# A change to a kernel

A Trainium2 kernel in raw Bass. Each change is traced through the code before it is run; then its result is given, and at the end why.

## The inputs

From the reference program:

~~~python
kernel_name = 'mk_flamingo_gated_d1_seqx_r4_e0b8fb'
~~~

The reference program's inputs, by name, type and shape:

~~~text
x: float32 [8, 512, 512]
ctx_2048: float32 [8, 1601, 512]
mask_BxS2_bk0: bool [8, 1601]
g_xattn: float32 [1]
g_ffn: float32 [1]
L0_ffn_w_gate: float32 [2048, 512]
L0_ffn_w_up: float32 [2048, 512]
L0_ffn_w_down: float32 [512, 2048]
~~~

## The kernel

This version passes the check below. Parts that the changes do not touch are left out, as marked.

~~~python
from contextlib import ExitStack
import concourse.bass as bass
from concourse import mybir
F32 = mybir.dt.float32
F32R = mybir.dt.float32r
BF16 = mybir.dt.bfloat16
I32 = mybir.dt.int32
U8 = mybir.dt.uint8
ALU = mybir.AluOpType
ACT = mybir.ActivationFunctionType
AX = mybir.AxisListType
NB = 8
NT = 4
T = NB * NT
D = 512
DC = D // 128
M = 1601
NS = 13
HEAD = M - 12 * 128
I = 2048
EPS = 1e-5
SCALE = float(D) ** -0.5
NEG = 1e30
MAGIC = 12582912.0
GUESS = 1597463007.0
RING = 16
KR = 4
NW = 6
class Sem:
    def __init__(self, h):
        self.h, self.n = h, 0
class Queues:
    def __init__(self, names):
        self.q = {n: [] for n in names}
        self.open = {n: [] for n in names}
        self.live = {}
    def op(self, eng, fn, waits=(), inc=None, by=1):
        def run(e):
            for s, v in waits:
                if v > 0:
                    e.wait_ge(s.h, v)
            ins = fn(e)
            if inc is not None:
                ins.then_inc(inc.h, by)
        self.q[eng].append(run)
        if inc is not None:
            inc.n += by
    def plain(self, eng, fn):
        self.q[eng].append(fn)
    def begin(self, eng, j):
        def run(e):
            cm = e.If(self.live[eng] > j)
            cm.__enter__()
            self.open[eng].append(cm)
        self.q[eng].append(run)
    def other(self, eng, body):
        def close(e):
            self.open[eng].pop().__exit__(None, None, None)
            cm = e.Else()
            cm.__enter__()
            self.open[eng].append(cm)
        def end(e):
            self.open[eng].pop().__exit__(None, None, None)
        self.q[eng].append(close)
        body()
        self.q[eng].append(end)
def flamingo(nc, x, ctxt, mask, gx, gf, wg_d, wu_d, wd_d, ident_d, lower_d, slots_d, rows_d, out):
# ... lines 68 to 70 left out
    with ExitStack() as ctx:
        def sb(name, shape, dt):
            return ctx.enter_context(nc.sbuf_tensor(name, shape, dt))
        def sem(name):
            return Sem(ctx.enter_context(nc.semaphore(name)))
# ... lines 76 to 78 left out
        S = sb("S", [128, NS, 512], F32)
        kr = sb("kr", [128, KR, D], F32)
# ... lines 81 to 86 left out
        dg = sb("dg", [128, NT, 128], F32)
        xa = sb("xa", [128, D], F32)
# ... lines 89 to 94 left out
        ident = sb("ident", [128, 128], F32)
        ones = sb("ones", [128, 128], F32)
# ... lines 97 to 109 left out
        bmx = sb("bmx", [128, NT], F32)
# ... lines 111 to 129 left out
        hi = sb("hi", [128, T], F32)
        hf = sb("hf", [128, T], F32)
        magic = sb("magic", [128, 2], F32)
        P = ctx.enter_context(nc.psum_tensor("P", [128, 8, 512], F32))
        with ExitStack() as part:
            stw = part.enter_context(nc.sbuf_tensor("stw", [128, 2, 2048], F32))
            junk = part.enter_context(nc.sbuf_tensor("junk", [128, 2048], BF16))
        with ExitStack() as part:
            wd = part.enter_context(nc.sbuf_tensor("wd", [128, 16, D], BF16))
            hqT = part.enter_context(nc.sbuf_tensor("hqT", [128, 2, 16, 128], BF16))
        xTh, xTl = xT[:, 0], xT[:, 1]
        kTh = kh[:, :, :].rearrange("p r (c n) -> p r c n", c=DC)
        kTl = kl[:, :, :].rearrange("p r (c n) -> p r c n", c=DC)
        Sf = S[:, :, :].rearrange("p a b -> p (a b)")
        E = Sf[:, 0:NB * NS * NS].rearrange("p (b j c) -> p b j c", b=NB, j=NS)
        EM = Sf[:, 1536:1536 + NB * NS * NS].rearrange("p (b j c) -> p b j c", b=NB, j=NS)
        ER = Sf[0:1, 3072:3072 + NB * NS * NS].rearrange("p (b j c) -> p b j c", b=NB, j=NS)
# ... lines 147 to 151 left out
        mS = Sf[:, 5280:5384]
        O = [0, 2, 1, 3]
        ST, TB, SUM, DB = [5, 7], 6, 7, 6
        QT, KTB = [4, 5], [4, 3]
        c_in, c_mk0, c_mk, c_g = sem("c_in"), sem("c_mk0"), sem("c_mk"), sem("c_g")
        c_one = sem("c_one")
        c_v, c_pe = sem("c_v"), sem("c_pe")
        c_tab, c_tg = sem("c_tab"), sem("c_tg")
        s_x = [sem(f"s_x{b}") for b in range(NB)]
        s_wl = [sem(f"s_wl{c}") for c in range(NW)]
        s_ab, s_ws, s_wa, s_wq, s_vw = (sem(n) for n in ("s_ab", "s_ws", "s_wa", "s_wq", "s_vw"))
        s_wt = [[sem(f"s_wt{m}{r}") for r in range(2)] for m in range(3)]
        s_st_, s_pn, s_rs = sem("s_st_"), sem("s_pn"), sem("s_rs")
        s_xn = sem("s_xn")
        s_kt, s_h, s_l = sem("s_kt"), sem("s_h"), sem("s_l")
        s_k1 = [sem(f"s_k1_{j}") for j in range(NS)]
        s_k2 = [sem(f"s_k2_{j}") for j in range(NS)]
        s_qk, s_ss, s_tt, s_mx = (sem(n) for n in ("s_qk", "s_ss", "s_tt", "s_mx"))
        s_bx, s_dg, s_bm = sem("s_bx"), sem("s_dg"), sem("s_bm")
        s_kc, s_kn, s_sub, s_ex, s_pc, s_p, s_pv = (
            sem(n) for n in ("s_kc", "s_kn", "s_sub", "s_ex", "s_pc", "s_p", "s_pv"))
        s_fi, s_fin = sem("s_fi"), sem("s_fin")
        b_v, b_xn, b_xi, b_xr, b_xq = (sem(n) for n in ("b_v", "b_xn", "b_xi", "b_xr", "b_xq"))
        b_xt = [sem(f"b_xt{i}") for i in range(2)]
        b_g, b_u, b_sg, b_hh, b_hp, b_hm, b_hr, b_hq = (
            sem(n) for n in ("b_g", "b_u", "b_sg", "b_hh", "b_hp", "b_hm", "b_hr", "b_hq"))
        b_ht = [sem(f"b_ht{i}") for i in range(2)]
        b_d, b_y = sem("b_d"), sem("b_y")
        s_out = [sem(f"s_out{b}") for b in range(NB)]
        Q = Queues(["sp", "act", "dve", "pe", "pool"])
        op = Q.op
        def tile(i):
            return xr[:, i % RING, :]
        def load_x(b):
            waits = [(s_wq, 10)] if b == 2 else [(s_wq, 11)] if b == 3 else [(s_out[b - 4], 16 * NT)] if b >= 4 else []
            s = NT * b % RING
            op("sp", lambda e: e.dma_start(xr[:, s:s + NT, :], x_t[b]), waits=waits, inc=s_x[b], by=16)
        op("sp", lambda e: e.dma_start(ident[:, :], ident_d), inc=c_in, by=16)
        load_x(0)
# ... lines 191 to 195 left out
        def stage(k):
            return places[k % NW]
        def load_chunk(k):
            m, c = divmod(k, 4)
            dst = stage(k)
            if m < 2:
                w = (wg_d, wu_d)[m][512 * c:512 * c + 512, :].rearrange("(t p) d -> p t d", p=128)
                dst = dst.rearrange("p (t d) -> p t d", t=4)
            else:
                w = wd_d[128 * c:128 * c + 128, :]
            op("sp", lambda e: e.dma_start(dst, w), waits=[(s_wq, k - NW + 1)], inc=s_wl[k % NW], by=16)
        for k in range(NW):
            load_chunk(k)
# ... lines 209 to 221 left out
        def tables():
            def dv(fn, waits=()):
                op("dve", fn, waits=list(waits) + [(c_v, c_v.n)], inc=c_v)
# ... lines 225 to 227 left out
            op("pe", lambda e: e.transpose(P[:, TB, 0:104], mkf[:, :], ident[0:104, 0:104]),
               waits=[(c_v, 3), (c_in, 64)], inc=c_pe)
            op("pe", lambda e: e.matmul(P[:, 5, 0:208], fb, lower[:, :], start=True, stop=True), inc=c_pe)
            op("pe", lambda e: e.matmul(P[:, 7, 0:2], ones[0:1, :], g2[:, :], start=True, stop=True),
               waits=[(c_g, 32)], inc=c_pe)
            op("act", lambda e: e.activation(tg[:, :], P[:, 7, 0:2], ACT.Tanh), waits=[(c_pe, 3)], inc=c_tg)
            op("act", lambda e: e.activation(onesr[:, :], ones[:, 0:2], ACT.Copy), waits=[(c_one, 1)], inc=c_tg)
            dv(lambda e: e.tensor_copy(mT[:, :, 0:12], P[:, TB, 0:96].rearrange("p (b c) -> p b c", b=NB)), [(c_pe, 1)])
            dv(lambda e: e.tensor_copy(mT[:, :, 12], P[:, TB, 96:104]))
# ... lines 237 to 257 left out
            op("dve", lambda e: e.tensor_copy(rI[:, :], rS[:, :]), waits=[(c_v, c_v.n)], inc=c_tab)
        def load_live(eng, b):
            def run(e):
                e.wait_ge(c_tab.h, 1)
                Q.live[eng] = e.value_load(nI[0:1, b:b + 1], min_val=0, max_val=NS)
            Q.plain(eng, run)
        def fill(eng, sems, count):
            def run(e):
                e.drain().then_inc(sems[0].h, count)
                for s in sems[1:]:
                    e.sem_inc(s.h, count)
            Q.plain(eng, run)
        def stats_tile(i, ready):
            op("dve", lambda e: e.bn_stats(bst[:, i % NT, :], tile(i)),
               waits=ready + ([(s_st_, s_st_.n)] if i % NT == 0 else []), inc=s_st_)
        def stats_end(r, used):
# ... lines 274 to 276 left out
            done = s_st_.n
            def pn(fn, waits=None, inc=None):
                op("pool", fn, waits=[(s_pn, s_pn.n)] if waits is None else waits, inc=inc or s_pn)
            v, y, a = nw[:, 0, :], nw[:, 1, :], nw[:, 2, :]
            pn(lambda e: e.tensor_scalar(v, mv[:, r, :, 1], EPS, None, ALU.add), [(s_st_, done), (s_rs, s_rs.n)] + used)
# ... lines 282 to 293 left out
        ln1, ln2 = {}, {}
        def stats1(b, t):
            stats_tile(NT * b + t, [(s_x[b], 16)])
            if t == NT - 1:
                ln1[b] = stats_end(0, [(s_xn, s_xn.n)])
        def stats2(b, t):
            stats_tile(NT * b + t, [(s_fin, NT * b + t + 1)])
            if t == NT - 1:
                ln2[b] = stats_end(1 + b % 2, [(b_xn, NT * (b - 1))])
        def weight_abs(k):
            op("act", lambda e: e.activation(junk[:, :], stage(k), ACT.Abs, accum_out=wacc[:, k:k + 1]),
               waits=[(s_wl[k % NW], 16 * (k // NW + 1)), (s_ab, s_ab.n)], inc=s_ab)
        def weight_scale(m):
            op("dve", lambda e: e.tensor_reduce(wsum[:, m:m + 1], wacc[:, 4 * m:4 * m + 4], AX.X, ALU.add),
               waits=[(s_ab, 4 * m + 4)], inc=s_ws)
            op("pool", lambda e: e.partition_all_reduce(wtot[:, m:m + 1], wsum[:, m:m + 1], 128,
                                                        bass.bass_isa.ReduceOp.add),
               waits=[(s_ws, m + 1)], inc=s_wa)
        def weight_thresholds(m):
            op("dve", lambda e: e.tensor_scalar(ws[:, m:m + 1], wtot[:, m:m + 1], 2.0 ** -20, EPS, ALU.mult, ALU.add),
               waits=[(s_wa, m + 1)], inc=s_vw)
            op("dve", lambda e: e.tensor_scalar(thr[:, m, 0:1], ws[:, m:m + 1], 0.5, None, ALU.mult),
               waits=[(s_vw, s_vw.n)], inc=s_vw)
            op("dve", lambda e: e.tensor_scalar(thr[:, m, 1:2], ws[:, m:m + 1], -0.5, None, ALU.mult), inc=s_vw)
            if m < 2:
                op("dve", lambda e: e.tensor_scalar(cw[:, m:m + 1], ws[:, m:m + 1], -1.0, None, ALU.mult), inc=s_vw)
            else:
                op("dve", lambda e: e.tensor_scalar(cw[:, m:m + 1], ws[:, m:m + 1], tg[:, 1:2], -1.0, ALU.mult, ALU.mult),
                   waits=[(c_tg, 1)], inc=s_vw)
        def turned(k):
            m, c = divmod(k, 4)
            return s_wt[m][c % 2], 16 * (c // 2 + 1)
        def all_turned(m):
            return [turned(4 * m + 2), turned(4 * m + 3)]
        def weight_quant(k):
            m, c = divmod(k, 4)
            w = wqn[:, k % 2, :]
            op("dve", lambda e: e.tensor_scalar(w, stage(k), thr[:, m, 0:1], None, ALU.is_gt),
               waits=[(s_vw, s_vw.n)] + ([turned(k - 2)] if k >= 2 else []), inc=s_vw)
            op("dve", lambda e: e.scalar_tensor_tensor(w, stage(k), thr[:, m, 1:2], w, ALU.is_lt, ALU.subtract),
               waits=[(s_vw, s_vw.n)], inc=s_wq)
            if m < 2:
                dst = (wg, wu)[m][:, 4 * c:4 * c + 4].rearrange("p t c i -> p (t c) i")
            else:
                dst = wd[:, :, 128 * c:128 * c + 128]
            op("sp", lambda e: e.dma_start_transpose(dst, w), waits=[(s_wq, k + 1)], inc=turned(k)[0], by=16)
            if k + NW < 12:
                load_chunk(k + NW)
        def split_transposed(src, bank, waits_pe, dst_h, dst_l, waits_act):
            def tr(e):
                for c in range(DC):
                    ins = e.transpose(P[:, bank, 128 * c:128 * c + 128], src[:, 128 * c:128 * c + 128], ident[:, :])
                return ins
            ps = P[:, bank, :].rearrange("p (c n) -> p c n", c=DC)
            op("pe", tr, waits=waits_pe, inc=s_kt)
            op("act", lambda e: e.activation(dst_h, ps, ACT.Copy), waits=[(s_kt, s_kt.n)] + waits_act, inc=s_h)
            op("dve", lambda e: e.tensor_tensor(dst_l, ps, dst_h.bitcast(F32), ALU.subtract),
               waits=[(s_h, s_h.n)], inc=s_l)
        def query(b, t):
            op("act", lambda e: e.activation(xa[:, :], tile(NT * b + t), ACT.Identity, bias=nb[:, 0, t:t + 1],
                                             scale=rst[:, 0, t:t + 1]),
               waits=[(s_rs, ln1[b]), (s_kt, s_kt.n)], inc=s_xn)
            split_transposed(xa[:, :], QT[t % 2], [(s_xn, s_xn.n), (s_l, s_l.n - 1 if t else s_l.n), (s_ss, NS * b),
                                                   (c_in, 64)],
                             xTh[:, :, 128 * t:128 * t + 128], xTl[:, :, 128 * t:128 * t + 128], [(s_qk, NS * b)])
        def fill_loads(sems, b, j):
            def run(e):
                for s in sems[j:]:
                    if b:
                        e.wait_ge(s.h, 16 * b)
                    e.sem_inc(s.h, 16)
            Q.plain("sp", run)
        def load_rows(b, j, waits, s):
            def run(e):
                e.wait_ge(c_tab.h, 1)
                for w, v in waits:
                    if v > 0:
                        e.wait_ge(w.h, v)
                row = e.value_load(rI[0:1, NS * b + j:NS * b + j + 1], min_val=0, max_val=NB * M - 128)
                e.dma_start(kr[:, j % KR, :], ctx_rows[bass.ds(row, 128), :]).then_inc(s.h, 16)
            Q.plain("sp", run)
        def nest(engines, body, tail):
            for j in range(1, NS):
                for e_ in engines:
                    Q.begin(e_, j)
                body(j)
            for e_ in engines:
                tail(e_, NS)
            for j in range(NS - 1, 0, -1):
                for e_ in engines:
                    Q.other(e_, lambda: tail(e_, j))
        def scores(b):
            n0 = NS * b
            at = {}
            def split(j):
                if j == 0:
                    at["k"] = s_kt.n
                base = at["k"]
                load_rows(b, j, [(s_kt, base + j - KR + 1) if j >= KR else (s_kn, n0)], s_k1[j])
                waits = [(s_k1[j], 16 * (b + 1)), (c_in, 64), (s_l, base + max(j - 1, 0))]
                if j == 1:
                    waits.append((b_hh, b_hh.n))
                split_transposed(kr[:, j % KR, :], KTB[j % 2], waits, kTh[:, j % 2], kTl[:, j % 2],
                                 [(s_qk, n0 + j - 1) if j >= 2 else (s_pv, n0)])
            def qk(j):
                base = at["k"]
                def run(e):
                    k = 0
                    for c in range(DC):
                        for kk, xx in ((kTh, xTh), (kTh, xTl), (kTl, xTh)):
                            ins = e.matmul(P[:, ST[j % 2], :], kk[:, j % 2, c, :], xx[:, c, :],
                                           start=(k == 0), stop=(k == 3 * DC - 1))
                            k += 1
                    return ins
                op("pe", run, waits=[(s_l, base + j + 1), (s_ss, n0 + max(j - 1, 0)), (s_fi, s_fi.n)], inc=s_qk)
            def store(j):
                op("act", lambda e: e.activation(S[:, j, :], P[:, ST[j % 2], :], ACT.Identity,
                                                 bias=bias[:, n0 + j:n0 + j + 1], scale=SCALE),
                   waits=[(s_qk, n0 + j + 1), (s_p, n0), (c_tab, 1)], inc=s_ss)
            def tr(j):
                def run(e):
                    for t in range(NT):
                        ins = e.transpose(P[:, TB, 128 * t:128 * t + 128], S[:, j, 128 * t:128 * t + 128], ident[:, :])
                    return ins
                op("pe", run, waits=[(s_ss, n0 + j + 1), (s_mx, n0 + j), (s_sub, n0), (b_y, b_d.n)], inc=s_tt)
            def peak(j):
                op("dve", lambda e: e.tensor_reduce(mx[:, b, :, j], P[:, TB, :].rearrange("p (t m) -> p t m", t=NT),
                                                    AX.X, ALU.max),
                   waits=[(s_tt, n0 + j + 1), (c_one, 2)], inc=s_mx)
            def tail(eng, j):
                if eng == "pe":
                    qk(j - 1)
                    if j >= 2:
                        tr(j - 2)
                    tr(j - 1)
                    sems = [s_kt, s_qk, s_tt]
                elif eng == "act":
                    store(j - 1)
                    sems = [s_h, s_ss]
                elif eng == "dve":
                    if j >= 2:
                        peak(j - 2)
                    peak(j - 1)
                    sems = [s_l, s_mx]
                else:
                    if j < NS:
                        fill_loads(s_k1, b, j)
                    return
                if j < NS:
                    fill(eng, sems, NS - j)
            def body(j):
                split(j)
                qk(j - 1)
                store(j - 1)
                if j >= 2:
                    tr(j - 2)
                    peak(j - 2)
            def first():
                split(0)
            def others():
                engines = ("sp", "pe", "act", "dve")
                for e_ in engines:
                    load_live(e_, b)
                nest(engines, body, tail)
                s_kt.n = s_h.n = s_l.n = at["k"] + NS
                for s in (s_qk, s_ss, s_tt, s_mx):
                    s.n = n0 + NS
            return first, others
        def peaks(b):
            op("dve", lambda e: e.tensor_reduce(bmx[:, :], mx[:, b, :, :], AX.X, ALU.max),
               waits=[(s_mx, NS * (b + 1))], inc=s_bx)
            for t in range(NT):
                op("dve", lambda e, t=t: e.tensor_scalar(dg[:, t, :], ident[:, :], bmx[:, t:t + 1], None, ALU.mult),
                   waits=[(s_bx, b + 1), (s_bm, b)] if t == 0 else [], inc=s_dg)
        def peaks_spread(b):
            op("pe", lambda e: e.matmul(P[:, TB, :], ones[:, :], dg[:, :, :].rearrange("p t n -> p (t n)"),
                                        start=True, stop=True),
               waits=[(s_dg, NT * (b + 1)), (c_one, 1), (b_y, b_d.n)], inc=s_bm)
        def values(b):
            n0 = NS * b
            seen = s_kt.n
            def keys(j):
                load_rows(b, j, [(s_kn, n0 + j - KR + 1) if j >= KR else (s_kt, seen)], s_k2[j])
                op("act", lambda e: e.activation(kh[:, j % 2, :], kr[:, j % KR, :], ACT.Copy),
                   waits=[(s_k2[j], 16 * (b + 1)), (s_pv, n0 + j - 1) if j >= 2 else (s_qk, n0 + NS)], inc=s_kc)
                op("pool", lambda e: e.tensor_tensor(kl[:, j % 2, :], kr[:, j % KR, :], kh[:, j % 2, :].bitcast(F32),
                                                     ALU.subtract),
                   waits=[(s_kc, n0 + j + 1)], inc=s_kn)
            def sub(j):
                op("dve", lambda e: e.tensor_tensor(S[:, j, :], S[:, j, :], P[:, TB, :], ALU.subtract),
                   waits=[(s_bm, b + 1), (s_ss, n0 + j + 1)], inc=s_sub)
            def exp(j):
                op("act", lambda e: e.activation(S[:, j, :], S[:, j, :], ACT.Exp),
                   waits=[(s_sub, n0 + j + 1)], inc=s_ex)
            def parts(j):
                op("dve", lambda e: e.tensor_copy(ph[:, j % 2, :], S[:, j, :]),
                   waits=[(s_ex, n0 + j + 1), (s_pv, n0 + max(j - 1, 0))], inc=s_pc)
                op("dve", lambda e: e.tensor_tensor(pl[:, j % 2, :], S[:, j, :], ph[:, j % 2, :].bitcast(F32),
                                                    ALU.subtract),
                   waits=[(s_pc, n0 + j + 1)], inc=s_p)
            def pv(j):
                n = b_hh.n
                free = [(b_hh, n - 1), (b_hh, n - 1), (b_sg, n), (b_hh, n)] if n and j == 0 else [None] * NT
                for t in range(NT):
                    def run(e, t=t):
                        a, z = ph[:, j % 2, 128 * t:128 * t + 128], pl[:, j % 2, 128 * t:128 * t + 128]
                        for k, (w, v) in enumerate(((a, kh), (a, kl), (z, kh))):
                            ins = e.matmul(P[:, O[t], :], w, v[:, j % 2, :], start=(j == 0 and k == 0), stop=(k == 2),
                                           skip_group_check=True)
                            if k != 1:
                                ins = e.matmul(P[:, SUM, 2 * t:2 * t + 2], w, onesr[:, :],
                                               start=(j == 0 and k == 0 and t == 0), stop=(k == 2),
                                               skip_group_check=True)
                        return ins
                    waits = [free[t]] if free[t] else []
                    if t == 0:
                        waits += [(s_p, n0 + j + 1), (s_kn, n0 + j + 1), (s_fin, NT * b), (s_ss, n0 + NS), (c_tg, 2)]
                    op("pe", run, waits=waits, inc=s_pv if t == NT - 1 else None)
            def tail(eng, j):
                sems = {"dve": [s_sub, s_pc, s_p], "act": [s_kc, s_ex], "pool": [s_kn], "pe": [s_pv]}
                if eng == "pe":
                    pv(j - 1)
                if j < NS:
                    if eng == "sp":
                        fill_loads(s_k2, b, j)
                    else:
                        fill(eng, sems[eng], NS - j)
            def body(j):
                keys(j)
                sub(j)
                exp(j)
                parts(j)
                pv(j - 1)
            def first():
                sub(0)
                exp(0)
                parts(0)
            def others():
                engines = ("sp", "pool", "dve", "act", "pe")
                for e_ in engines:
                    load_live(e_, b)
                nest(engines, body, tail)
                for s in (s_sub, s_pc, s_p, s_ex, s_kc, s_kn, s_pv):
                    s.n = n0 + NS
            return lambda: keys(0), first, others
        def readout(b):
            op("dve", lambda e: e.reciprocal(fo[:, 0, :], P[:, SUM, 0:2 * NT].rearrange("p (t a) -> p t a", a=2)[:, :, 0]),
               waits=[(s_pv, NS * (b + 1)), (s_fin, NT * b)], inc=s_fi)
            op("dve", lambda e: e.tensor_scalar(fo[:, 1, :], fo[:, 0, :], vld[:, b:b + 1], None, ALU.mult),
               waits=[(s_fi, s_fi.n)], inc=s_fi)
            for t in range(NT):
                op("dve", lambda e, t=t: e.scalar_tensor_tensor(
                    tile(NT * b + t), P[:, O[t], :], fo[:, 1, t:t + 1], tile(NT * b + t), ALU.mult, ALU.add),
                   waits=[(s_fi, s_fi.n)] if t == 0 else [], inc=s_fin)
        def pre_norm(i):
            b, t = divmod(i, NT)
            r = 1 + b % 2
            op("act", lambda e: e.activation(xn[:, i % 2, :], tile(i), ACT.Identity, bias=nb[:, r, t:t + 1],
                                             scale=rst[:, r, t:t + 1]),
               waits=[(s_rs, ln2[b]), (b_xq, i - 1)], inc=b_xn)
        def pre_max(i):
            op("dve", lambda e: e.tensor_reduce(am[:, i:i + 1], xn[:, i % 2, :], AX.X, ALU.max,
                                                apply_absolute_value=True),
               waits=[(b_xn, i + 1)], inc=b_v)
            op("dve", lambda e: e.tensor_scalar(xs[:, i:i + 1], am[:, i:i + 1], 1.0 / 127.0, EPS, ALU.mult, ALU.add),
               waits=[(b_v, b_v.n)], inc=b_v)
            op("dve", lambda e: e.reciprocal(xi[:, i:i + 1], xs[:, i:i + 1]), waits=[(b_v, b_v.n)], inc=b_xi)
            op("dve", lambda e: e.tensor_scalar(sg_[:, i, :], cw[:, 0:2], xs[:, i:i + 1], None, ALU.mult),
               waits=[(s_vw, s_vw.n)], inc=b_xi)
        def pre_round(i):
            op("act", lambda e: e.activation(xn[:, i % 2, :], xn[:, i % 2, :], ACT.Identity, bias=magic[:, 0:1],
                                             scale=xi[:, i:i + 1]),
               waits=[(b_xi, 2 * i + 2), (c_one, 4)], inc=b_xr)
        def pre_cast(i):
            op("dve", lambda e: e.tensor_scalar(xq[:, :], xn[:, i % 2, :], MAGIC, None, ALU.subtract),
               waits=[(b_xr, i + 1)] + ([(b_xt[(i - 1) % 2], 16 * ((i - 1) // 2 + 1))] if i else []), inc=b_xq)
            op("sp", lambda e: e.dma_start_transpose(xqT[:, i % 2], xq[:, :]),
               waits=[(b_xq, i + 1), (b_u, 4 * (i - 1))], inc=b_xt[i % 2], by=16)
        def gate_up(i, q, fin=0):
            n = 4 * i + q
            for w, bank, s, m in ((wg, n % 2, b_g, 0), (wu, 2 + n % 2, b_u, 1)):
                def run(e, w=w, bank=bank):
                    for c in range(DC):
                        ins = e.matmul(P[:, bank, :], xqT[:, i % 2, c, :], w[:, 4 * q:4 * q + 4, c, :],
                                       start=(c == 0), stop=(c == DC - 1))
                    return ins
                waits = [(b_xt[i % 2], 16 * (i // 2 + 1)), (s_fin, fin and fin + 2 * q + m + 1), (s_l, s_l.n)] + all_turned(m)
                waits.append((b_sg, n - 1) if m == 0 else (b_hh, n - 1))
                op("pe", run, waits=waits, inc=s)
        def silu(i, q):
            n = 4 * i + q
            op("act", lambda e: e.activation(sg[:, n % 2, :], P[:, n % 2, :], ACT.Silu, scale=sg_[:, i, 0:1]),
               waits=[(b_g, n + 1), (b_hh, n - 1), (b_xi, 2 * i + 2)], inc=b_sg)
        def hidden(i, q):
            n = 4 * i + q
            op("dve", lambda e: e.scalar_tensor_tensor(h[:, i % 2, 512 * q:512 * q + 512], P[:, 2 + n % 2, :],
                                                       sg_[:, i, 1:2], sg[:, n % 2, :], ALU.mult, ALU.mult),
               waits=[(b_u, n + 1), (b_sg, n + 1), (b_hq, 2 * (i - 1)), (s_wq, 12 if i else 9)], inc=b_hh)
        def hid_max(i, q):
            op("dve", lambda e: e.tensor_reduce(hp[:, i, q:q + 1], h[:, i % 2, 512 * q:512 * q + 512], AX.X, ALU.max,
                                                apply_absolute_value=True),
               waits=[(b_hh, 4 * i + q + 1)], inc=b_hp)
        def hid_scale(i):
            op("dve", lambda e: e.tensor_reduce(hm[:, i:i + 1], hp[:, i, :], AX.X, ALU.max),
               waits=[(b_hp, 4 * i + 4)], inc=b_hm)
            op("dve", lambda e: e.tensor_scalar(hs[:, i:i + 1], hm[:, i:i + 1], 1.0 / 127.0, EPS, ALU.mult, ALU.add),
               waits=[(b_hm, b_hm.n)], inc=b_hm)
            op("dve", lambda e: e.reciprocal(hi[:, i:i + 1], hs[:, i:i + 1]), waits=[(b_hm, b_hm.n)], inc=b_hm)
            op("dve", lambda e: e.tensor_scalar(hf[:, i:i + 1], hs[:, i:i + 1], cw[:, 2:3], None, ALU.mult), inc=b_hm)
        def hid_round(i, a):
            v = h[:, i % 2, 1024 * a:1024 * a + 1024]
            op("act", lambda e: e.activation(v, v, ACT.Identity, bias=magic[:, 0:1], scale=hi[:, i:i + 1]),
               waits=[(b_hm, 4 * i + 4), (c_one, 4)], inc=b_hr)
        def hid_cast(i, a):
            op("act", lambda e: e.activation(hq[:, 1024 * a:1024 * a + 1024], h[:, i % 2, 1024 * a:1024 * a + 1024],
                                             ACT.Identity, bias=magic[:, 1:2]),
               waits=[(b_hr, 2 * i + a + 1)] + ([(b_ht[(i - 1) % 2], 16 * ((i - 1) // 2 + 1))] if i else []), inc=b_hq)
            if a == 1:
                op("sp", lambda e: e.dma_start_transpose(hqT[:, i % 2], hq[:, :]),
                   waits=[(b_hq, 2 * i + 2), (b_d, i - 1), (s_ab, 12)], inc=b_ht[i % 2], by=16)
        def down(i):
            def run(e):
                for c in range(16):
                    ins = e.matmul(P[:, DB, :], hqT[:, i % 2, c, :], wd[:, c, :], start=(c == 0), stop=(c == 15))
                return ins
            op("pe", run, waits=[(b_ht[i % 2], 16 * (i // 2 + 1)), (b_y, i), (s_sub, s_sub.n)] + all_turned(2), inc=b_d)
        def finish(i):
            op("dve", lambda e: e.scalar_tensor_tensor(tile(i), P[:, DB, :], hf[:, i:i + 1], tile(i), ALU.mult, ALU.add),
               waits=[(b_d, i + 1)], inc=b_y)
            op("sp", lambda e: e.dma_start(out_t[i], tile(i)), waits=[(b_y, i + 1)], inc=s_out[i // NT], by=16)
        for t in range(NT):
            stats1(0, t)
        for t in range(NT):
            query(0, t)
        tables()
        for k in range(4):
            weight_abs(k)
        weight_scale(0)
        k_first, k_others = scores(0)
        k_first()
        k_others()
        weight_thresholds(0)
        weight_quant(0)
        weight_quant(1)
        weight_abs(4)
        weight_abs(5)
        peaks(0)
        peaks_spread(0)
        v_keys, v_first, v_others = values(0)
        v_keys()
        v_first()
        weight_quant(2)
        weight_quant(3)
        v_others()
        for k in (6, 7):
            weight_abs(k)
        weight_scale(1)
# ... lines 651 to 653 left out
        for t in range(NT):
            stats1(1, t)
        weight_thresholds(1)
        for t in range(NT):
            weight_quant(4 + t)
            query(1, t)
        pre_norm(0)
        pre_max(0)
        pre_round(0)
        pre_cast(0)
        for k in range(8, 12):
            weight_abs(k)
        weight_scale(2)
        for i in range(T + 2):
            g, t = divmod(i, NT)
            b = g + 1
            att = b < NB and i < T
            more = b + 1 < NB and i < T
            for q in range(4):
                if i < T:
                    gate_up(i, q, NT * b if att and t == 2 and q < 2 else 0)
                    silu(i, q)
                if q == 0 and i + 1 < T:
                    pre_norm(i + 1)
                if 1 <= i <= T:
                    (hid_round if q < 2 else hid_cast)(i - 1, q % 2)
                if i < T and q:
                    hid_max(i, q - 1)
                if i + 1 < T:
                    if q == 0:
                        pre_max(i + 1)
                    elif q == 1:
                        pre_round(i + 1)
                    elif q == 2:
                        pre_cast(i + 1)
                if g == 0 and t == 0 and q < 4:
                    if q == 0:
                        weight_thresholds(2)
                    weight_quant(8 + q)
                    if 1 <= q <= 2:
                        load_x(1 + q)
                if att:
                    if (t, q) == (0, 0):
                        k_first, k_others = scores(b)
                        k_first()
                    if more and t == (g == 0):
                        stats1(b + 1, q)
                    if (t, q) == (1, 0):
                        peaks(b)
                        peaks_spread(b)
                        v_keys, v_first, v_others = values(b)
                        v_keys()
                    if (t, q) == (1, 2):
                        v_first()
                    if t == 2 and q < 2:
                        stats2(b, 2 * q)
                        stats2(b, 2 * q + 1)
                    if more and (t, q) in ((2, 2), (2, 3), (3, 0), (3, 2)):
                        query(b + 1, {(2, 2): 0, (2, 3): 1, (3, 0): 2, (3, 2): 3}[t, q])
                if i < T:
                    hidden(i, q)
            if att and t == 1:
                v_others()
            if i >= 2:
                down(i - 2)
            if i < T:
                hid_max(i, 3)
                hid_scale(i)
            if att and t == 1:
                readout(b)
            if i >= 2:
                finish(i - 2)
            if t == 2 and g >= 1 and g + 3 < NB:
                load_x(g + 3)
            if att and t == 0:
                k_others()
        def end(e):
            for s in s_out:
                e.wait_ge(s.h, 16 * NT)
        Q.plain("sp", end)
        block = ctx.enter_context(nc.Block())
        def play(name):
            def run(e):
                for f in Q.q[name]:
                    f(e)
            return run
# ... lines 740 to 744 left out
def kernel(x, ctx_2048, mask_BxS2_bk0, g_xattn, g_ffn, L0_ffn_w_gate, L0_ffn_w_up, L0_ffn_w_down):
# ... lines 746 to 756 left out
    arrays = {
# ... lines 758 to 761 left out
        "in_slots": np.tile(np.arange(1, NS + 1, dtype=np.float32), (128, 1)),
# ... lines 763 to 765 left out
    args = [nc.dram_tensor(k, a.shape, mybir.dt.from_np(a.dtype), kind="ExternalInput").ap() for k, a in arrays.items()]
    out = nc.dram_tensor("out_0", (NB, 512, D), F32, kind="ExternalOutput").ap()
# ... lines 768 to 770 left out
~~~

## The check

Each version is built for the chip and then run in the instruction-level simulator with its race detector on. The run must end, and the outputs must be finite and agree with the reference within bounds. A version can fail by a data race, a semaphore race, a deadlock, NaN or inf, wrong values, a read of memory that it has not written, or a refusal by the build. The simulator fills memory that was never written with NaN and refuses most reads of bytes that still belong to an earlier tile.

## Change 1, to the kernel above

~~~diff
--- before.py
+++ after.py
@@ -130,6 +130,7 @@
         hi = sb("hi", [128, T], F32)
         hf = sb("hf", [128, T], F32)
         magic = sb("magic", [128, 2], F32)
+        tick = sb("tick", [128, 1], F32)
         P = ctx.enter_context(nc.psum_tensor("P", [128, 8, 512], F32))
         with ExitStack() as part:
             stw = part.enter_context(nc.sbuf_tensor("stw", [128, 2, 2048], F32))
@@ -152,7 +153,7 @@
         mS = Sf[:, 5280:5384]
         O = [0, 2, 1, 3]
         ST, TB, SUM, DB = [5, 7], 6, 7, 6
-        QT, KTB = [4, 5], [4, 3]
+        QT, KTB = [5, 7], [4, 3]
         c_in, c_mk0, c_mk, c_g = sem("c_in"), sem("c_mk0"), sem("c_mk"), sem("c_g")
         c_one = sem("c_one")
         c_v, c_pe = sem("c_v"), sem("c_pe")
@@ -170,7 +171,7 @@
         s_bx, s_dg, s_bm = sem("s_bx"), sem("s_dg"), sem("s_bm")
         s_kc, s_kn, s_sub, s_ex, s_pc, s_p, s_pv = (
             sem(n) for n in ("s_kc", "s_kn", "s_sub", "s_ex", "s_pc", "s_p", "s_pv"))
-        s_fi, s_fin = sem("s_fi"), sem("s_fin")
+        s_fi, s_fin, s_tk = sem("s_fi"), sem("s_fin"), sem("s_tk")
         b_v, b_xn, b_xi, b_xr, b_xq = (sem(n) for n in ("b_v", "b_xn", "b_xi", "b_xr", "b_xq"))
         b_xt = [sem(f"b_xt{i}") for i in range(2)]
         b_g, b_u, b_sg, b_hh, b_hp, b_hm, b_hr, b_hq = (
@@ -339,26 +340,29 @@
             op("sp", lambda e: e.dma_start_transpose(dst, w), waits=[(s_wq, k + 1)], inc=turned(k)[0], by=16)
             if k + NW < 12:
                 load_chunk(k + NW)
-        def split_transposed(src, bank, waits_pe, dst_h, dst_l, waits_act):
+        def turn_blocks(src, bank, waits):
             def tr(e):
                 for c in range(DC):
                     ins = e.transpose(P[:, bank, 128 * c:128 * c + 128], src[:, 128 * c:128 * c + 128], ident[:, :])
                 return ins
+            op("pe", tr, waits=waits + [(c_in, 64)], inc=s_kt)
+        def split(bank, dst_h, dst_l, waits):
             ps = P[:, bank, :].rearrange("p (c n) -> p c n", c=DC)
-            op("pe", tr, waits=waits_pe, inc=s_kt)
-            op("act", lambda e: e.activation(dst_h, ps, ACT.Copy), waits=[(s_kt, s_kt.n)] + waits_act, inc=s_h)
+            op("act", lambda e: e.activation(dst_h, ps, ACT.Copy), waits=[(s_kt, s_h.n + 1)] + waits, inc=s_h)
             op("dve", lambda e: e.tensor_tensor(dst_l, ps, dst_h.bitcast(F32), ALU.subtract),
                waits=[(s_h, s_h.n)], inc=s_l)
-        def query(b, t):
+        def query_norm(b, t):
             op("act", lambda e: e.activation(xa[:, :], tile(NT * b + t), ACT.Identity, bias=nb[:, 0, t:t + 1],
                                              scale=rst[:, 0, t:t + 1]),
                waits=[(s_rs, ln1[b]), (s_kt, s_kt.n)], inc=s_xn)
-            split_transposed(xa[:, :], QT[t % 2], [(s_xn, s_xn.n), (s_l, s_l.n - 1 if t else s_l.n), (s_ss, NS * b),
-                                                   (c_in, 64)],
-                             xTh[:, :, 128 * t:128 * t + 128], xTl[:, :, 128 * t:128 * t + 128], [(s_qk, NS * b)])
-        def fill_loads(sems, b, j):
+        def query_turn(b, t):
+            turn_blocks(xa[:, :], QT[t % 2], [(s_xn, s_xn.n), (s_l, s_kt.n - 1 if t else s_kt.n), (s_ss, NS * b),
+                                              (s_fi, 2 * b if t % 2 else 0)])
+        def query_split(b, t):
+            split(QT[t % 2], xTh[:, :, 128 * t:128 * t + 128], xTl[:, :, 128 * t:128 * t + 128], [(s_qk, NS * b)])
+        def fill_loads(sems, b, j, high):
             def run(e):
-                for s in sems[j:]:
+                for s in sems[j:high]:
                     if b:
                         e.wait_ge(s.h, 16 * b)
                     e.sem_inc(s.h, 16)
@@ -372,29 +376,40 @@
                 row = e.value_load(rI[0:1, NS * b + j:NS * b + j + 1], min_val=0, max_val=NB * M - 128)
                 e.dma_start(kr[:, j % KR, :], ctx_rows[bass.ds(row, 128), :]).then_inc(s.h, 16)
             Q.plain("sp", run)
-        def nest(engines, body, tail):
-            for j in range(1, NS):
+        def loads(b, low, high, waits, sems):
+            load_live("sp", b)
+            def one(j):
+                load_rows(b, j, waits(j), sems[j])
+            def tail(eng, j):
+                if j < high:
+                    fill_loads(sems, b, j, high)
+            if low == 0:
+                one(0)
+            nest(["sp"], one, tail, max(low, 1), high)
+        def nest(engines, body, tail, low=1, high=NS):
+            for j in range(low, high):
                 for e_ in engines:
                     Q.begin(e_, j)
                 body(j)
             for e_ in engines:
-                tail(e_, NS)
-            for j in range(NS - 1, 0, -1):
+                tail(e_, high)
+            for j in range(high - 1, low - 1, -1):
                 for e_ in engines:
                     Q.other(e_, lambda: tail(e_, j))
         def scores(b):
             n0 = NS * b
             at = {}
-            def split(j):
+            def room(j):
+                return [(s_kt, at["k"] + j - KR + 1) if j >= KR else (s_kn, n0)]
+            def turn(j):
                 if j == 0:
                     at["k"] = s_kt.n
-                base = at["k"]
-                load_rows(b, j, [(s_kt, base + j - KR + 1) if j >= KR else (s_kn, n0)], s_k1[j])
-                waits = [(s_k1[j], 16 * (b + 1)), (c_in, 64), (s_l, base + max(j - 1, 0))]
+                waits = [(s_k1[j], 16 * (b + 1)), (s_l, at["k"] + max(j - 1, 0)), (b_y, NT * (b - 2))]
                 if j == 1:
                     waits.append((b_hh, b_hh.n))
-                split_transposed(kr[:, j % KR, :], KTB[j % 2], waits, kTh[:, j % 2], kTl[:, j % 2],
-                                 [(s_qk, n0 + j - 1) if j >= 2 else (s_pv, n0)])
+                turn_blocks(kr[:, j % KR, :], KTB[j % 2], waits)
+            def parts(j):
+                split(KTB[j % 2], kTh[:, j % 2], kTl[:, j % 2], [(s_qk, n0 + j - 1) if j >= 2 else (s_pv, n0)])
             def qk(j):
                 base = at["k"]
                 def run(e):
@@ -435,45 +450,42 @@
                         peak(j - 2)
                     peak(j - 1)
                     sems = [s_l, s_mx]
-                else:
-                    if j < NS:
-                        fill_loads(s_k1, b, j)
-                    return
                 if j < NS:
                     fill(eng, sems, NS - j)
             def body(j):
-                split(j)
+                turn(j)
+                parts(j)
                 qk(j - 1)
                 store(j - 1)
                 if j >= 2:
                     tr(j - 2)
                     peak(j - 2)
-            def first():
-                split(0)
             def others():
-                engines = ("sp", "pe", "act", "dve")
+                loads(b, KR, NS, room, s_k1)
+                engines = ("pe", "act", "dve")
                 for e_ in engines:
                     load_live(e_, b)
                 nest(engines, body, tail)
                 s_kt.n = s_h.n = s_l.n = at["k"] + NS
                 for s in (s_qk, s_ss, s_tt, s_mx):
                     s.n = n0 + NS
-            return first, others
+            return lambda: loads(b, 0, KR, room, s_k1), lambda: turn(0), lambda: parts(0), others
         def peaks(b):
             op("dve", lambda e: e.tensor_reduce(bmx[:, :], mx[:, b, :, :], AX.X, ALU.max),
-               waits=[(s_mx, NS * (b + 1))], inc=s_bx)
-            for t in range(NT):
-                op("dve", lambda e, t=t: e.tensor_scalar(dg[:, t, :], ident[:, :], bmx[:, t:t + 1], None, ALU.mult),
-                   waits=[(s_bx, b + 1), (s_bm, b)] if t == 0 else [], inc=s_dg)
+               waits=[(s_mx, NS * (b + 1)), (s_dg, b)], inc=s_bx)
+            op("pool", lambda e: e.tensor_tensor(dg[:, :, :], ident[:, :].unsqueeze(1).broadcast_to([128, NT, 128]),
+                                                 bmx[:, :].unsqueeze(2).broadcast_to([128, NT, 128]), ALU.mult),
+               waits=[(s_bx, b + 1), (s_bm, b), (c_in, 64)], inc=s_dg)
         def peaks_spread(b):
             op("pe", lambda e: e.matmul(P[:, TB, :], ones[:, :], dg[:, :, :].rearrange("p t n -> p (t n)"),
                                         start=True, stop=True),
-               waits=[(s_dg, NT * (b + 1)), (c_one, 1), (b_y, b_d.n)], inc=s_bm)
+               waits=[(s_dg, b + 1), (c_one, 1), (b_y, b_d.n)], inc=s_bm)
         def values(b):
             n0 = NS * b
             seen = s_kt.n
+            def room(j):
+                return [(s_kn, n0 + j - KR + 1) if j >= KR else (s_kt, seen)]
             def keys(j):
-                load_rows(b, j, [(s_kn, n0 + j - KR + 1) if j >= KR else (s_kt, seen)], s_k2[j])
                 op("act", lambda e: e.activation(kh[:, j % 2, :], kr[:, j % KR, :], ACT.Copy),
                    waits=[(s_k2[j], 16 * (b + 1)), (s_pv, n0 + j - 1) if j >= 2 else (s_qk, n0 + NS)], inc=s_kc)
                 op("pool", lambda e: e.tensor_tensor(kl[:, j % 2, :], kr[:, j % KR, :], kh[:, j % 2, :].bitcast(F32),
@@ -514,28 +526,25 @@
                 if eng == "pe":
                     pv(j - 1)
                 if j < NS:
-                    if eng == "sp":
-                        fill_loads(s_k2, b, j)
-                    else:
-                        fill(eng, sems[eng], NS - j)
+                    fill(eng, sems[eng], NS - j)
             def body(j):
                 keys(j)
                 sub(j)
                 exp(j)
                 parts(j)
                 pv(j - 1)
-            def first():
-                sub(0)
-                exp(0)
-                parts(0)
             def others():
-                engines = ("sp", "pool", "dve", "act", "pe")
+                loads(b, KR, NS, room, s_k2)
+                engines = ("pool", "dve", "act", "pe")
                 for e_ in engines:
                     load_live(e_, b)
                 nest(engines, body, tail)
                 for s in (s_sub, s_pc, s_p, s_ex, s_kc, s_kn, s_pv):
                     s.n = n0 + NS
-            return lambda: keys(0), first, others
+            return (lambda: loads(b, 0, KR, room, s_k2), lambda: keys(0), lambda: sub(0), lambda: exp(0),
+                    lambda: parts(0), others)
+        def silu_table(b):
+            op("act", lambda e: e.activation(tick[:, :], ones[:, 0:1], ACT.Silu), waits=[(s_tk, b)], inc=s_tk)
         def readout(b):
             op("dve", lambda e: e.reciprocal(fo[:, 0, :], P[:, SUM, 0:2 * NT].rearrange("p (t a) -> p t a", a=2)[:, :, 0]),
                waits=[(s_pv, NS * (b + 1)), (s_fin, NT * b)], inc=s_fi)
@@ -611,26 +620,32 @@
             if a == 1:
                 op("sp", lambda e: e.dma_start_transpose(hqT[:, i % 2], hq[:, :]),
                    waits=[(b_hq, 2 * i + 2), (b_d, i - 1), (s_ab, 12)], inc=b_ht[i % 2], by=16)
+        def bank(i):
+            return KTB[0] if i % NT == NT - 1 and i // NT + 2 < NB else DB
         def down(i):
             def run(e):
                 for c in range(16):
-                    ins = e.matmul(P[:, DB, :], hqT[:, i % 2, c, :], wd[:, c, :], start=(c == 0), stop=(c == 15))
+                    ins = e.matmul(P[:, bank(i), :], hqT[:, i % 2, c, :], wd[:, c, :], start=(c == 0), stop=(c == 15))
                 return ins
-            op("pe", run, waits=[(b_ht[i % 2], 16 * (i // 2 + 1)), (b_y, i), (s_sub, s_sub.n)] + all_turned(2), inc=b_d)
+            op("pe", run, waits=[(b_ht[i % 2], 16 * (i // 2 + 1)), (b_y, i), (s_sub, s_sub.n), (s_l, s_l.n)] + all_turned(2), inc=b_d)
         def finish(i):
-            op("dve", lambda e: e.scalar_tensor_tensor(tile(i), P[:, DB, :], hf[:, i:i + 1], tile(i), ALU.mult, ALU.add),
+            op("dve", lambda e: e.scalar_tensor_tensor(tile(i), P[:, bank(i), :], hf[:, i:i + 1], tile(i), ALU.mult, ALU.add),
                waits=[(b_d, i + 1)], inc=b_y)
             op("sp", lambda e: e.dma_start(out_t[i], tile(i)), waits=[(b_y, i + 1)], inc=s_out[i // NT], by=16)
         for t in range(NT):
             stats1(0, t)
         for t in range(NT):
-            query(0, t)
+            query_norm(0, t)
+            query_turn(0, t)
+            query_split(0, t)
         tables()
         for k in range(4):
             weight_abs(k)
         weight_scale(0)
-        k_first, k_others = scores(0)
-        k_first()
+        k_load, k_turn, k_parts, k_others = scores(0)
+        k_load()
+        k_turn()
+        k_parts()
         k_others()
         weight_thresholds(0)
         weight_quant(0)
@@ -639,12 +654,11 @@
         weight_abs(5)
         peaks(0)
         peaks_spread(0)
-        v_keys, v_first, v_others = values(0)
-        v_keys()
-        v_first()
+        for step in values(0):
+            step()
         weight_quant(2)
         weight_quant(3)
-        v_others()
+        silu_table(0)
         for k in (6, 7):
             weight_abs(k)
         weight_scale(1)
@@ -656,28 +670,48 @@
         weight_thresholds(1)
         for t in range(NT):
             weight_quant(4 + t)
-            query(1, t)
+            query_norm(1, t)
+            query_turn(1, t)
+            query_split(1, t)
         pre_norm(0)
         pre_max(0)
         pre_round(0)
         pre_cast(0)
+        pre_norm(1)
         for k in range(8, 12):
             weight_abs(k)
         weight_scale(2)
         for i in range(T + 2):
             g, t = divmod(i, NT)
-            b = g + 1
-            att = b < NB and i < T
-            more = b + 1 < NB and i < T
+            b, c = g + 1, g + 2
+            live = i < T
+            att = live and b < NB
+            more = live and c < NB
+            if att and t == 0:
+                k_load, k_turn, k_parts, k_others = scores(b)
+                k_load()
+            if att and t == 1:
+                v_load, v_keys, v_sub, v_exp, v_parts, v_others = values(b)
+                v_load()
             for q in range(4):
-                if i < T:
+                if live:
                     gate_up(i, q, NT * b if att and t == 2 and q < 2 else 0)
+                if att and (t, q) == (0, 0):
+                    k_turn()
+                if att and (t, q) == (1, 2):
+                    peaks_spread(b)
+                if more and (t, q) in ((2, 3), (3, 1), (3, 3)):
+                    query_turn(c, 1 + ((2, 3), (3, 1), (3, 3)).index((t, q)))
+                if live:
                     silu(i, q)
-                if q == 0 and i + 1 < T:
-                    pre_norm(i + 1)
+                if live:
+                    hidden(i, q)
                 if 1 <= i <= T:
-                    (hid_round if q < 2 else hid_cast)(i - 1, q % 2)
-                if i < T and q:
+                    if q == 0:
+                        hid_round(i - 1, 1)
+                    elif q <= 2:
+                        hid_cast(i - 1, q - 1)
+                if live and q:
                     hid_max(i, q - 1)
                 if i + 1 < T:
                     if q == 0:
@@ -686,47 +720,62 @@
                         pre_round(i + 1)
                     elif q == 2:
                         pre_cast(i + 1)
-                if g == 0 and t == 0 and q < 4:
+                if i >= 3 and q == 1 and late:
+                    finish(i - 3)
+                if i == 0:
                     if q == 0:
                         weight_thresholds(2)
                     weight_quant(8 + q)
                     if 1 <= q <= 2:
                         load_x(1 + q)
                 if att:
-                    if (t, q) == (0, 0):
-                        k_first, k_others = scores(b)
-                        k_first()
+                    if (t, q) == (0, 1):
+                        k_parts()
                     if more and t == (g == 0):
-                        stats1(b + 1, q)
+                        stats1(c, q)
                     if (t, q) == (1, 0):
                         peaks(b)
-                        peaks_spread(b)
-                        v_keys, v_first, v_others = values(b)
                         v_keys()
-                    if (t, q) == (1, 2):
-                        v_first()
+                    if (t, q) == (1, 3):
+                        v_sub()
                     if t == 2 and q < 2:
                         stats2(b, 2 * q)
                         stats2(b, 2 * q + 1)
-                    if more and (t, q) in ((2, 2), (2, 3), (3, 0), (3, 2)):
-                        query(b + 1, {(2, 2): 0, (2, 3): 1, (3, 0): 2, (3, 2): 3}[t, q])
-                if i < T:
-                    hidden(i, q)
-            if att and t == 1:
-                v_others()
+                    if more and (t, q) in ((2, 1), (3, 0), (3, 2)):
+                        query_norm(c, 1 + ((2, 1), (3, 0), (3, 2)).index((t, q)))
+                    if more and (t, q) in ((3, 0), (3, 2)):
+                        query_split(c, 1 + q // 2)
             if i >= 2:
                 down(i - 2)
-            if i < T:
+            if live:
+                if att and t == 1:
+                    v_exp()
+                    v_parts()
                 hid_max(i, 3)
                 hid_scale(i)
+                if i + 2 < T and not (att and t == 1):
+                    pre_norm(i + 2)
+                hid_round(i, 0)
+            late = not (att and t == 0) and i < T + 1
+            if i >= 2 and not late:
+                finish(i - 2)
+            if att and t == 0:
+                k_others()
             if att and t == 1:
+                pre_norm(i + 2)
+                if more:
+                    query_norm(c, 0)
+                v_others()
+                if more:
+                    query_turn(c, 0)
                 readout(b)
-            if i >= 2:
-                finish(i - 2)
+                silu_table(b)
+                if more:
+                    query_split(c, 0)
+            if more and t == 3:
+                query_split(c, 3)
             if t == 2 and g >= 1 and g + 3 < NB:
                 load_x(g + 3)
-            if att and t == 0:
-                k_others()
         def end(e):
             for s in s_out:
                 e.wait_ge(s.h, 16 * NT)
~~~

### Trace

1. Hunks in order.
 - A tile `tick` [128,1] is added.
 - `QT` moves from banks [4,5] to [5,7].
 - Semaphore `s_tk` is added.
 - `split_transposed` becomes `turn_blocks` (PE, `s_kt`) and `split` (ACT `s_h`, DVE `s_l`). `query` becomes norm, turn and split.
 - `fill_loads` gains `high`. `loads` puts the row loads (`kr`, `s_k1`, `s_k2`) in SP nests of their own, 0..3 and 4..12.
 - `peaks` builds `dg` in one Pool op, so `s_dg` counts 1 per b.
 - `silu_table` is new.
 - `down` and `finish` take bank 4 for some i.
 - The prologue and main loop are reordered: `hidden` moves forward inside q, `hid_round(i, 0)` and `pre_norm(i + 2)` move to the end of i, and `finish` is sometimes one trip late.

2. Loads. With live = 2, the low nest loads j = 0 and 1, and its Else for j=2 runs `sems[2:4]`. The high nest's outermost Else, j=4, runs `sems[4:13]`. All 13 semaphores gain 16 once. `room(j)` reads `at["k"]` only for j >= 4, after `turn(0)` has set it. The loads with j < 4 wait `(s_kn, n0)` or `(s_kt, seen)`, which guard the previous readers of `kr`.

3. Split counts. `split` waits `(s_kt, s_h.n + 1)`. That is right only if turns and splits are emitted in one order. For c the turns come at the end of t=1, then (2,3), (3,1), (3,3). The splits come at the end of t=1, then (3,0), (3,2), the end of t=3. The order agrees. `query_turn(c,3)` needs `s_l` up to split 1, emitted at (3,0). `query_norm` waits all emitted turns before it rewrites `xa`, and each turn precedes the next norm.

4. Banks 5 and 7 for queries. Bank 5 was read by `store`, and `(s_ss, NS * b)` covers that. Bank 7 also holds SUM: `(s_fi, 2 * b if t % 2 else 0)` asks for both reads of `readout(c-1)`. `readout` adds 2 per b, so the count fits. `qk` later waits `s_l` past all four query splits. In the prologue, `readout(0)` and part of `tables` are left out, so their ordering is not judged here.

5. Bank 4 for `down`. At i=5, `down(3)` has 3 % 4 = 3 and 0 + 2 < 8, so it takes bank 4 while `peaks_spread(2)` owns bank 6. Its `(s_l, s_l.n)` waits for the key splits that read bank 4. `finish(3)` comes at i=6, q=1. The next `turn(0)`, b=3 at i=8, waits `(b_y, 4)`, which is exactly `finish(3)`. For `down(27)`, 6 + 2 < 8 is false and bank 6 is free. Closed.

6. `late`. Trip 0 sets it False, trips 1 to 3 True, trip 4 False after finishing 2. Trip 5 skips, trip 6 finishes 3. Trip 33 finishes 30 at q=1 and 31 at the end. No tile is skipped or doubled, and `down(k)` finds `b_y` >= k already emitted.

7. `peaks`. `bmx` is rewritten after `(s_dg, b)`, and `dg` after `(s_bm, b)`. The Pool operands `ident`, `bmx` and `dg` are all SBUF, so the Trainium skill's bar on GpSimd touching PSUM is not broken. `tick` is written by ACT only, and `ones` is behind ACT's earlier `(c_one, 1)` wait.

8. Moved FFN ops. `pre_norm(i + 2)` waits `(b_xq, i + 1)`, with casts through i+1 already emitted. `ln2[b]` exists by the end of t=2, when tile 4b is first normalised. `hid_round(i,0)` still precedes `hid_round(i,1)`, so `2 * i + a + 1` holds.

9. `hidden` carries `(s_wq, 12 if i else 9)`. Does moving it forward cross the increment it needs? `s_wq` gains 1 per `weight_quant`, on the second DVE op, and the transpose's `(s_wq, k + 1)` confirms one increment per k. Before the loop come k = 0,1, then 2,3, then `weight_quant(4 + t)` for t = 0..3: eight, so `s_wq` = 8.
 - In the old loop at i=0, q=0, `weight_thresholds(2)` and `weight_quant(8 + q)` preceded `hidden(i, q)`, so the ninth increment came first on DVE.
 - In the new loop `hidden(0, 0)` follows `silu(0, 0)`, and `weight_quant(8 + q)` stands further down under `if i == 0:`.

10. Could another engine supply the ninth increment? Both ops of `weight_quant` are `op("dve", ...)`, and no `fill` list or printed `inc` elsewhere names `s_wq`. The wait is `e.wait_ge` on the DVE stream, ahead of weight 8 on that same stream. Each engine has its own instruction stream and program counter, and the Trainium skill gives VectorE a strict FIFO, so nothing behind the wait can pass it. DVE stops with `s_wq` at 8.

11. What follows the stop? SP's `load_chunk` calls for k = 6..11 need at most `s_wq` = 6, so they do not help. The transpose of chunk 8 waits `(s_wq, 9)` on SP. PE runs on until `gate_up` needs `(s_l, s_l.n)` from DVE. ACT stalls on `b_xi`, which DVE also supplies. No path returns to `s_wq`, whatever the mask or input data, since this point lies outside every If.

12. Weighing. Banks, counts and load nests close in the printed lines. The forecast is a certain hang at i=0, q=0: DVE waits for its own later `weight_quant(8)`, on every schedule. No fault found earlier would be met first.

Verdict before the run: it deadlocks (chance of passing: 3 in 100).

### Result

The version deadlocked.

~~~text
DeadlockException: Deadlock detected!
simulate(): machine quiescent with 14 timeline(s) still parked — deadlock:
  Core 0: DVE waits for an instruction of its own.
  The program has branches, so an instruction said to be still to come may never run.
  Core 0: DVE is stuck at I-12561 (TensorScalarPtr, kernel.py:598): s_wq (Sem126) is 8 and must be >= 9. DVE I-12581 (TensorScalarPtr, kernel.py:334) would add 1, but comes 11 instructions after this wait, on the same engine; 3 more instructions would add to it.
  Core 0: ACT is stuck at I-8150 (EventSemaphore, just before kernel.py:573): b_xi 
~~~

## Trying a fix

Steps 9 and 10 found this fault: the stuck `s_wq` wait, 8 against 9, is `hidden(0, 0)`'s, and the later same-engine increment belongs to `weight_quant(8)`. The message is cut inside ACT's `b_xi` line. The quantising block must precede `hidden` on DVE; its wait stays.

~~~diff
--- before.py
+++ after.py
@@ -705,4 +705,10 @@
                 if live:
                     silu(i, q)
+                if i == 0:
+                    if q == 0:
+                        weight_thresholds(2)
+                    weight_quant(8 + q)
+                    if 1 <= q <= 2:
+                        load_x(1 + q)
                 if live:
                     hidden(i, q)
@@ -723,10 +729,4 @@
                 if i >= 3 and q == 1 and late:
                     finish(i - 3)
-                if i == 0:
-                    if q == 0:
-                        weight_thresholds(2)
-                    weight_quant(8 + q)
-                    if 1 <= q <= 2:
-                        load_x(1 + q)
                 if att:
                     if (t, q) == (0, 1):
~~~

`weight_quant(8)` now raises `s_wq` to 9 before `hidden(0, 0)` waits; all twelve increments are emitted before `hidden(1, 0)`. Its thresholds need only `weight_scale(2)`, emitted before the loop. On SP, `load_x(2)` and `load_x(3)` still follow chunks 9 and 10, and `load_x(3)` now precedes the transpose of `pre_cast(1)`, which closes no cycle. The main risk is a race or stall in the reordered loop that the early stop hid. Chance of passing: 82 in 100.

The patched version passed the check.

The run confirms that moving the block cures the deadlock, though the version was not run on a chip; the feared later race or stall did not appear. "need only `weight_scale(2)`" is false: the `cw` op for m = 2 also waits `(c_tg, 1)`, raised in `tables()` before the loop. Of the block, only `weight_quant(8)` had to move, with `weight_thresholds(2)` ahead of it, whose `thr` it reads. Moving chunks 9 to 11 too keeps `hidden(0, 1)` to `hidden(0, 3)` behind their trip's `weight_quant`, as before the change; they still stand ahead of `hid_max` and the `pre_` steps of their q. Later trips are as change 1 left them.

## Why change 1 failed

A wait recorded ahead of its only producer on one engine can never be met. The rule comes from the code's single `"dve"` queue and the message; the Trainium skill's hang guide lists unsatisfiable semaphore waits as a cause. Before the change, `weight_quant(8 + q)` stood ahead of `hidden(i, q)` in the same trip. A chip would hang too (not run).

The trace in hindsight. The forecast was right and by the real cause. Step 9 decided it, and step 10 ruled out other engines among the printed lines.

Step 4 is false in one phrase, "asks for both reads of `readout(c-1)`": of its two `s_fi` ops only `reciprocal` reads bank 7 (`SUM`); the second reads `fo[:, 0, :]` and `vld`. The count of 2 per b stands, and the close is unaffected. Step 6 has the order in trip 4 reversed: `late` is set False first, and `finish(2)` then runs because of it. Step 10's "Both ops of `weight_quant`" leaves out a third, the `op("sp", ...)` transpose; it adds to `turned(k)[0]` and not to `s_wq`, so the conclusion stands.

The patched version leaves the load nests, banks, `late` logic and split counts as they were, and it passes, so the check found no fault in what steps 2 to 8 cover. Step 4 left the prologue around `readout(0)` and `tables` unjudged.

To carry over. When an instruction is moved within one engine's recorded order, count each semaphore it waits on at the new place. Check that every increment it needs from its own engine still comes before it, and that no increment it needs from another engine waits, directly or through others, for something behind it. Include first-trip special cases such as `9` here.
